# A change to a kernel

A Trainium2 kernel in Tile for eight cores. Each change is traced through the code before it is run; then its result is given, and at the end why.

## The inputs

From the reference program:

~~~python
kernel_name = 'mk_adaln_d1_jaxref_r8_0be8da'
~~~

The reference program's inputs, by name, type and shape, before any split over the cores:

~~~text
L0_attn_x: bfloat16 [8, 512, 128]
L0_attn_pre_norm_w: bfloat16 [128]
L0_attn_conv_w: bfloat16 [128, 1, 4]
L0_attn_conv_b: bfloat16 [128]
L0_attn_w_a: bfloat16 [128, 128]
L0_attn_w_i: bfloat16 [128, 128]
L0_attn_w_v: bfloat16 [128, 128]
L0_attn_out_proj_w: bfloat16 [128, 128]
L0_attn_decay_bias: bfloat16 [128]
L0_attn_ffn_norm_w: bfloat16 [128]
L0_attn_w_gate_up: bfloat16 [1024, 128]
L0_attn_w_down: bfloat16 [128, 512]
L0_ffn_gamma: bfloat16 [128]
L0_ffn_beta: bfloat16 [128]
L0_ffn_Wr: bfloat16 [128, 8]
L0_ffn_br: bfloat16 [8]
L0_ffn_W1: bfloat16 [8, 128, 512]
L0_ffn_b1: bfloat16 [8, 512]
L0_ffn_W2: bfloat16 [8, 512, 128]
L0_ffn_b2: bfloat16 [8, 128]
L0_c: bfloat16 [8, 128]
L0_wmod: bfloat16 [128, 768]
~~~

## The kernel

This version passes the check below. Parts that the changes do not touch are left out, as marked.

~~~python
from contextlib import ExitStack
from concourse import mybir
from concourse.masks import make_identity
from concourse.replica_groups import PhysicalAddress, get_dma_mask_from_physical, logical_to_physical_core_id
F32 = mybir.dt.float32
BF = mybir.dt.bfloat16
ALU = mybir.AluOpType
ACT = mybir.ActivationFunctionType
AX = mybir.AxisListType
ET = mybir.EngineType
ALL = ("core_a", "core_b", "hbm")
LNEXP = "natural_log_exp_and_others"
def input_shard_spec():
    return {"L0_attn_x": (ALL, None, None), "L0_c": (ALL, None)}
def kernel(tc, ins, outs):
    nc = tc.nc
    pe, act, dve, pool, sp = nc.tensor, nc.scalar, nc.vector, nc.gpsimd, nc.sync
    out = outs[0]
    g = lambda k: ins[k][(slice(None),) * len(ins[k].shape)]
    with ExitStack() as es:
        sb = es.enter_context(tc.sbuf_pool(name="sb", bufs=1))
        ps = es.enter_context(tc.psum_pool(name="ps", bufs=1))
        def S(shape, dt, name):
            return sb.tile(shape, dt, name=name)
        def bank(tag, bufs, shape=(128, 512), dt=F32):
            return ps.tile(list(shape), dt, name=tag, tag=tag, bufs=bufs)
        W = lambda: bank("w", 4)
# ... lines 28 to 54 stand in the diff
        load(wo[:], g("L0_attn_out_proj_w"))
        wgu = S([128, 2, 4, 128], BF, "wgu")
        load(wgu[:], g("L0_attn_w_gate_up").rearrange("(h p c) d -> p h c d", h=2, c=4))
        fnw = col("L0_attn_ffn_norm_w")
        wd = S([128, 128, 4], BF, "wd")
        load(wd[:], g("L0_attn_w_down").rearrange("d (p c) -> d p c", c=4))
        w1 = S([128, 8, 128, 4], BF, "w1")
        w2 = S([128, 8, 4, 128], BF, "w2")
        b1 = S([128, 8, 4], BF, "b1")
        def load_w2(lo, hi):
            load(w2[:, lo:hi], g("L0_ffn_W2")[lo:hi].rearrange("e (p c) h -> p e c h", c=4))
        def load_w1(lo, hi):
            load(w1[:, lo:hi], g("L0_ffn_W1")[lo:hi].rearrange("e d (p c) -> d e p c", c=4))
        load_w2(0, 2)
        load(b1[:], g("L0_ffn_b1").rearrange("e (p c) -> p e c", c=4))
        bet = col("L0_ffn_beta")
        load_w1(0, 4)
        load_w1(4, 8)
        load_w2(2, 4)
        load_w2(4, 8)
        gam = col("L0_ffn_gamma")
        wr = S([128, 8], BF, "wr")
        load(wr[:], g("L0_ffn_Wr"))
        b2 = S([8, 128], BF, "b2")
# ... lines 79 to 85 stand in the diff
        dve.memset(junk[:], 0.0)
        ident = S([128, 128], BF, "ident")
        make_identity(nc, ident[:])
        identf = S([128, 128], F32, "identf")
        pool.tensor_copy(identf[:], ident[:])
        eln = S([128, 1], F32, "eln")
        dve.memset(eln[:], 1e-5)
        erm = S([128, 1], F32, "erm")
        dve.memset(erm[:], 1e-6)
        hnT = S([128, 515], BF, "hnT")
        dve.memset(hnT[:, 0:3], 0.0)
        tmask = S([32, 4], F32, "tmask")
        ones1 = S([1, 128], BF, "ones1")
        dve.memset(ones1[:], 1.0)
        mhalf = S([128, 2], F32, "mhalf")
        pool.memset(mhalf[:], -0.5)
        onesc = S([128, 256], F32, "onesc")
# ... lines 103 to 108 stand in the diff
        for ev in every:
            pool.memset(ev[:, 1:8], 0.0)
        def warm(n, cols=256):
            t_ = bank("jk", 1)
            for _ in range(n):
                pe.matmul(t_[:, 0:cols], om[:], junk[:, 0:cols], start=True, stop=True)
        warm(12)
        xs = lambda h, j: x_sb[:, h, j, :]
        mv = S([128, 2, 2, 2], F32, "mv")
        st = S([128, 2, 2, 6], F32, "st")
        lnv = S([128, 2, 2], F32, "lnv")
        rs = S([128, 2, 2], F32, "rs")
        z = S([128, 2, 2, 128], F32, "z")
        ce_ = S([128, 1], F32, "ce_")
        sc_ = S([128, 1], BF, "sc_")
        mod = S([128, 6], F32, "mod")
        sa, ca, ga, sb_, cb, gb = [mod[:, i:i + 1] for i in range(6)]
        def stats(h):
            for j in range(2):
                dve.bn_stats(st[:, h, j, :], xs(h, j))
            for j in range(2):
                dve.bn_aggr(mv[:, h, j, :], st[:, h, j, :])
        def rstd(h):
            act.activation(lnv[:, h], mv[:, h, :, 1], ACT.Ln, bias=eln[:])
# ... lines 133 to 143 stand in the diff
            zps[h] = W()
# ... lines 145 to 169 stand in the diff
            for j in range(2):
                pe.transpose(xtp[:, 256 * h + 128 * j:256 * h + 128 * j + 128], xs(h, j), ident[:])
        mp = W()
        mpb = bank("xo", 2)
        def modcol(i, o):
            one = i in (1, 4)
# ... lines 176 to 231 stand in the diff
        pool.tensor_scalar(sgn[:], sgn[:], -1.0, None, op0=ALU.add)
# ... lines 233 to 264 stand in the diff
        a = S([128, 512], F32, "a")
        ig = S([128, 512], F32, "ig")
        iv = S([128, 512], F32, "iv")
        a2 = S([128, 512], F32, "a2")
        def gate(h, j, q, c0=0):
            for k in range(4):
                pe.matmul(q[:, c0:c0 + 256], wk[:, k, j, :], hnT[:, k + 256 * h:k + 256 * h + 256], start=(k == 0), stop=(k == 3))
            return q
        qa0 = gate(0, 1, W())
        qa1 = gate(1, 1, W())
# ... lines 275 to 290 stand in the diff
        act.activation(HV(a, 0), qa0[:, 0:256], ACT.Sigmoid, bias=bias[:, 1:2])
# ... lines 292 to 304 stand in the diff
        w = S([128, 512], F32, "w_")
        s_ = S([128, 512], F32, "s_")
        rec = S([128, 512], BF, "rec")
        def decay(h):
            for n in range(4):
                if h == 0 and n % 2 == 0:
                    dve.tensor_scalar(HV(ac, n // 2), HV(a, n // 2), 1e-10, None, op0=ALU.max)
                c0 = 256 * h + 64 * n
                dve.tensor_tensor_scan(cd[:, c0:c0 + 64], ac[:, c0:c0 + 64], onesc[:, 0:64], 1e10, op0=ALU.mult, op1=ALU.mult)
        decay(0)
# ... lines 315 to 320 stand in the diff
        wdT = S([128, 4, 128], BF, "wdT")
        wdTc = S([128, 4, 128], BF, "wdTc")
        wgp = [ps.tile([128, 512], BF, name="w", tag="w", bufs=4), ps.tile([128, 512], BF, name="xo", tag="xo", bufs=2)]
        wdp = bank("tr", 1)
# ... lines 325 to 337 stand in the diff
            dve.scalar_tensor_tensor(HV(s_, h), HV(w, h), 1e-4, HV(cd, h), op0=ALU.max, op1=ALU.mult)
        dve.tensor_tensor_scan(HV(rec, 0), HV(ac, 0), HV(s_, 0), 0.0, op0=ALU.mult, op1=ALU.add)
        dve.tensor_tensor_scan(HV(rec, 1), HV(ac, 1), HV(s_, 1), rec[:, 255:256], op0=ALU.mult, op1=ALU.add)
        w2g = S([128, 8, 4, 128], BF, "w2g")
        def scale_w2(es):
            for e in es:
                pool.tensor_tensor(w2g[:, e], w2[:, e], gbb.unsqueeze(1).to_broadcast([128, 4, 128]), op=ALU.mult)
        scale_w2(range(1))
        pool.tensor_copy(betB[:], bet[:].to_broadcast([128, 128]))
        pool.tensor_scalar(rb1[:], b1[:], 0.0, None, op0=ALU.max)
        scale_w2(range(1, 6))
        pool.tensor_copy(gamf[:], gam[:])
        pool.tensor_tensor(csg[:], csb[:], gamf[:], op=ALU.mult)
        sq2 = S([128, 512], BF, "sq2")
        hn2T = S([128, 512], BF, "hn2T")
        x1s, m2, xos = [], [], []
        def xo_pre(h):
            xo = bank("xo", 2)
            xos.append(xo)
            pe.matmul(xo[:, 0:256], dgaC[:], HV(hb, h), start=True, stop=False)
            pe.matmul(xo[:, 0:256], Cm[:], HV(xT, h), start=False, stop=False)
            pe.matmul(xo[:, 0:256], woT[:, 1], HV(rec, h), start=False, stop=False)
        gq = [None, None]
        def g_pre(h):
            q = gq[h] = W() if h else bank("jk", 1)
            pe.matmul(q[:, 0:256], Ng[:], HV(hb, h), start=True, stop=False)
            pe.matmul(q[:, 0:256], N0[:], HV(xT, h), start=False, stop=False)
            pe.matmul(q[:, 0:256], woT[:, 3], HV(rec, h), start=False, stop=False)
        tk = lambda ap, h, j: tj(HV(ap, h))[:, j, :]
        bs = [None]
        def bs_mm(h, lhs, rhs, stop=False):
            for j in range(2):
                t = 2 * h + j
                pe.matmul(bs[0][:, t * 128:(t + 1) * 128], lhs(j), rhs(j), start=False, stop=stop)
        for h in range(2):
            x1s.append(W())
            m2.append(W())
            pe.matmul(x1s[h][:, 0:256], ident[:], HV(hb, h), start=True, stop=False)
        b1ps = bank("jk", 1)
        b1v = b1ps[:, 0:32].rearrange("p (a b) -> p a b", a=8)
        pe.matmul(b1v, ident[:], b1[:], start=True, stop=False)
        def b1mm(es):
# ... lines 380 to 395 stand in the diff
                e, c = ces.pop(0)
                pe.matmul(cp[:, e:e + 1], w2g[:, e, c, :], rb1[:, e, c:c + 1], start=(c == 0), stop=(c == 3))
        rt = S([128, 4], F32, "rt")
        x1c = S([128, 512], F32, "x1c")
        def rms2_stats(h):
# ... lines 401 to 407 stand in the diff
            for c in range(2):
                pe.matmul(m2[h][:, 256 + 128 * c:384 + 128 * c], rt[:, 2 * h + c:2 * h + c + 1].to_broadcast([128, 128]), identf[:], start=True, stop=True)
# ... lines 410 to 436 stand in the diff
        sq3 = S([128, 512], BF, "sq3")
        sqg = S([128, 512], BF, "sqg")
        gB = S([128, 512], BF, "gB")
        hcb = S([128, 512], BF, "hcb")
        zb = S([128, 512], BF, "zb")
        zgg = S([128, 512], F32, "zgg")
        xnT = S([128, 512], BF, "xnT")
        cmp = S([128, 2, 6, 2], F32, "cmp")
        hc, stb = xos, [None, None]
        def xo_down(h, cs):
            for c in cs:
                pe.matmul(xos[h][:, 0:256], wdTc[:, c, :], HV(av[:, c], h), start=False, stop=(c == 3))
        def g_down(h, cs):
            for c in cs:
                pe.matmul(gq[h][:, 0:256], wdN[:, c, :], HV(av[:, c], h), start=False, stop=(c == 3))
        slp = S([128, 2, 256], F32, "slp")
        def glu(h, c):
            gp = W()
            pe.matmul(gp[:, 0:256], wguT[:, 0, c, :], HV(hn2T, h), start=True, stop=True)
            pe.matmul(gp[:, 256:512], wguT[:, 1, c, :], HV(hn2T, h), start=True, stop=True)
            if (h, c) == (0, 0):
                act.activation(slp[:, 0], gp[:, 0:256], ACT.Silu)
                return gp
            sl = sb.tile([128, 256], F32, name="sl", tag="sl", bufs=4)
            act.activation(sl[:], gp[:, 0:256], ACT.Silu)
            dve.tensor_tensor(HV(av[:, c], h), sl[:], gp[:, 256:512], op=ALU.mult)
        gp0 = glu(0, 0)
        glu(0, 1)
        act.copy(slp[:, 1], gp0[:, 256:512])
        pool.tensor_tensor(HV(av[:, 0], 0), slp[:, 0], slp[:, 1], op=ALU.mult)
        glu(0, 2)
# ... lines 468 to 473 stand in the diff
        glu(1, 3)
        scale_w2(range(6, 8))
        dve.tensor_scalar(De[:], cp[:, 16:17], 0.5, 1e-5, op0=ALU.mult, op1=ALU.add)
        def b2_sq(h):
            act.activation(HV(sq3, h), hc[h][:, 0:256], ACT.Square)
            dve.tensor_copy(HV(gB, h), gq[h][:, 0:256])
            act.activation(HV(sqg, h), gq[h][:, 0:256], ACT.Square)
        def b2_stats(h):
            stb[h] = W()
            for i, (src, v) in enumerate(((sq3, om[:, 0:1]), (gB, csm[:]), (sqg, om[:, 0:1]))):
                for c in range(2):
                    k = 256 * h + 128 * c
                    pe.matmul(stb[h][:, 2 * i + c:2 * i + c + 1], src[:, k:k + 128], v, start=True, stop=True)
        def b2_rows(h, dst, k):
            for c in range(2):
                pe.matmul(dst[:, 128 * c:128 * c + 128], cmp[:, h, k, c:c + 1].to_broadcast([128, 128]), identf[:], start=True, stop=True)
        def b2_scales(h):
            A, r3, pB, t, v, r4 = [cmp[:, h, i] for i in range(6)]
            s = stb[h]
            dve.tensor_scalar(A, s[:, 0:2], 1e-5, None, op0=ALU.add)
            pool.tensor_tensor(r3, A, mhalf[:], op=ALU.pow)
            dve.reciprocal(pB, A)
            dve.tensor_tensor(pB, pB, s[:, 4:6], op=ALU.mult)
            dve.tensor_tensor(t, r3, s[:, 2:4], op=ALU.mult)
            dve.scalar_tensor_tensor(v, t, De[:], pB, op0=ALU.add, op1=ALU.add)
            b2_rows(h, s[:, 256:512], 1)
            pool.tensor_tensor(r4, v, mhalf[:], op=ALU.pow)
            dve.scalar_tensor_tensor(HV(zgg, h), HV(gB, h), gamf[:], s[:, 256:512], op0=ALU.mult, op1=ALU.mult)
        def b2_xn(h):
            p4 = W()
            b2_rows(h, p4[:, 0:256], 5)
            dve.scalar_tensor_tensor(HV(xnT, h), HV(zgg, h), csg[:], p4[:, 0:256], op0=ALU.add, op1=ALU.mult)
        def b2_z(h):
            dve.tensor_tensor(HV(zb, h), HV(hcb, h), stb[h][:, 256:512], op=ALU.mult)
        def bs_av(h, c0, c1):
            for c in range(c0, c1):
                bs_mm(h, lambda j: tk(av[:, c], h, j), lambda j: wdT[:, c, :])
        xo_down(0, range(4))
        g_down(0, range(4))
        b2_sq(0)
        xo_down(1, range(3))
        g_down(1, range(3))
        b2_stats(0)
        b2_scales(0)
        xo_down(1, (3,))
        g_down(1, (3,))
        b2_sq(1)
        act.copy(HV(hcb, 0), hc[0][:, 0:256])
        bs[0] = bank("jk", 1)
        pe.matmul(bs[0][:].rearrange("p (a b) -> p a b", a=4), om[:], sgb.unsqueeze(1).to_broadcast([128, 4, 128]), start=True, stop=False)
        bs_mm(0, lambda j: ident[:], lambda j: xs(0, j))
        b2_stats(1)
        bs_mm(1, lambda j: ident[:], lambda j: xs(1, j))
        act.copy(HV(hcb, 1), hc[1][:, 0:256])
        act.preload_act_table_set("exp_and_others")
        bs_av(0, 0, 4)
        b2_xn(0)
        b2_scales(1)
        pe.matmul(cp[:, 48:56], betB[:], wr[:], start=True, stop=True)
        pe.matmul(cp[:, 8:16], b2[:], ident[0:8, 0:8], start=True, stop=True)
        cemm(32)
        brb = S([128, 8], F32, "brb")
        ce = S([128, 8], F32, "ce")
        cb2 = S([128, 8], F32, "cb2")
        tot = S([128, 1], F32, "tot")
        ddT = S([128, 4, 8], F32, "ddT")
        dve.tensor_tensor(brb[:], cp[:, 48:56], br[:], op=ALU.add)
        b2_z(0)
        acc = S([128, 4, 128], F32, "acc")
        dd = S([32, 128], BF, "dd")
        ddd = S([32, 4, 128], BF, "ddd")
        lg = S([128, 4, 8], F32, "lg")
        t8 = S([128, 4, 8], F32, "t8")
        G = S([128, 4, 8], F32, "G")
        mk = S([128, 4, 8], F32, "mk")
        sm = S([128, 4], F32, "sm")
        GT = S([32, 128], BF, "GT")
        bc = lambda ap: ap.to_broadcast([128, 4, 8])
        lp = cp[:, 64:96]
        def logits(h):
# ... lines 554 to 556 left out
        def router(k):
            if k == 0:
                dve.tensor_tensor(lg[:], lp.rearrange("p (a b) -> p a b", a=4), brb[:].unsqueeze(1).to_broadcast([128, 4, 8]), op=ALU.add)
                for t in range(4):
                    dve.max(t8[:, t], lg[:, t])
            elif k == 1:
                dve.tensor_tensor(mk[:], lg[:], bc(t8[:, :, 1:2]), op=ALU.is_ge)
                dve.tensor_tensor(lg[:], lg[:], bc(t8[:, :, 0:1]), op=ALU.subtract)
            elif k == 2:
                act.activation(G[:], lg[:], ACT.Exp)
            elif k == 3:
                dve.reduce_sum(sm[:], G[:], axis=AX.X)
                dve.reciprocal(sm[:], sm[:])
                dve.tensor_tensor(G[:], G[:], mk[:], op=ALU.mult)
                dve.tensor_tensor(G[:], G[:], bc(sm[:].unsqueeze(2)), op=ALU.mult)
# ... lines 572 to 574 left out
        def up_(e, hs, on_dve=(2,), cs=range(4)):
            lo, hi = cols(hs)
            h1 = h1s[e] if e in h1s else sb.tile([128, 4, 512], BF, name="h1", tag="h1", bufs=4)
            for c in cs:
                q = W()
                pe.matmul(q[:, 0:hi - lo], w1[:, e, :, c], xnT[:, lo:hi], start=True, stop=True)
                if c in on_dve:
                    dve.tensor_scalar(h1[:, c, lo:hi], q[:, 0:hi - lo], b1f[:, e, c:c + 1], 0.0, op0=ALU.add, op1=ALU.max)
                else:
                    act.activation(h1[:, c, lo:hi], q[:, 0:hi - lo], ACT.Relu, bias=b1f[:, e, c:c + 1])
            h1s[e] = h1
        ys = {}
        def dn(e, ts, tag=None):
            h1 = h1s[e]
            if tag:
                ys[e] = bank(tag, 2 if tag == "xo" else 1)
# ... lines 591 to 595 left out
        def gating(e, hs):
            y = ys[e]
            for h in hs:
                for j in range(2):
                    t = 2 * h + j
                    dve.scalar_tensor_tensor(osb(t) if e == 7 else acc[:, t], y[:, t * 128:(t + 1) * 128], G[:, t, e:e + 1],
                                             acc[:, t], op0=ALU.mult, op1=ALU.add)
        H0, H1, HB = (0,), (1,), (0, 1)
        def gtr():
            gtp = cp[0:32, 256:384]
            pe.transpose(gtp, G[:].rearrange("p t e -> p (t e)"), identf[:])
            act.copy(GT[:], gtp)
        A, B = (0, 1), (2, 3)
        dve.tensor_copy(ce[:], cp[:, 0:8])
        dve.scalar_tensor_tensor(cb2[:], cp[:, 8:16], gb, ce[:], op0=ALU.mult, op1=ALU.add)
# ... lines 611 to 613 left out
        for h in range(2):
            bs_mm(h, lambda j: tk(hb, h, j), lambda j: dga[:])
            bs_mm(h, lambda j: tk(rec, h, j), lambda j: woT[:, 2])
# ... lines 617 to 620 left out
        for _ in range(6):
            pe.matmul(cp[:, 384:512], om[:], junk[:, 0:128], start=True, stop=True)
        logits(0)
        dve.reduce_sum(tot[:], cb2[:], axis=AX.X)
        dve.tensor_scalar(ddT[:], ce[:].unsqueeze(1).to_broadcast([128, 4, 8]), -1.0, tot[:], op0=ALU.mult, op1=ALU.add)
# ... lines 626 to 631 left out
        dn(0, (0,), "xo")
# ... lines 633 to 636 left out
        pe.transpose(cp[0:32, 128:256], ddT[:].rearrange("p t e -> p (t e)"), identf[:])
        dn(0, (2,))
        router(2)
        act.copy(dd[:], cp[0:32, 128:256])
        pool.tensor_tensor(ddd[:], dd[:].unsqueeze(1).to_broadcast([32, 4, 128]), tmask[:].unsqueeze(2).to_broadcast([32, 4, 128]), op=ALU.mult)
# ... lines 642 to 645 left out
        dn(1, (0,), "xo")
# ... lines 647 to 652 left out
        act.copy(acc[:].rearrange("p a b -> p (a b)"), bs[0][:])
# ... lines 654 to 657 left out
        tag = iter(("jk", "xo", "xo", "tr", "jk", "xo", "xo", "tr", "jk"))
# ... lines 659 to 697 left out
        for (a, b), ev in zip(pieces, every):
            for r0, r1 in ((0, 1), (1, 8)):
                sp.dma_start(out=out[r0:r1].rearrange("b (h p j) d -> p b h (j d)", h=2, j=2)[:, :, a // 2], in_=ev[:, r0:r1, :])
~~~

## The check

Each version is built for the chip and then run in the instruction-level simulator with its race detector on. The run must end, and the outputs must be finite and agree with the reference within bounds. A version can fail by a data race, a semaphore race, a deadlock, NaN or inf, wrong values, a read of memory that it has not written, or a refusal by the build. The simulator fills memory that was never written with NaN and refuses most reads of bytes that still belong to an earlier tile. Tile gives a tile its slot at its first write; tiles of one tag take their slots in the order in which the code first writes them, while other ready work may be reordered; a deadlock over slots is found when the kernel is built. The race detector takes semaphore waits and drains, with what follows from them, as order. Queue order serves between TensorE's matmuls and transposes, except in the row-tile case below; on another engine it does not order a compute instruction's write after an earlier compute instruction's read, whatever the distance. It also counts as data races, when nothing orders them, two engines on one PSUM bank and 32-partition quadrant, reads included; two matmuls from different row tiles of one tiling mode into one bank and quadrant; and two Pool instructions in which different Q7 cores both read or both write the same 16 partitions, the cores being counted from each operand's start partition. A wait on an engine's compute instruction covers its earlier compute instructions. Most reads of SBUF or PSUM bytes last written under another tensor's name are refused, padding included.

## Change 1, to the kernel above

~~~diff
--- before.py
+++ after.py
@@ -28,27 +28,28 @@
         TR = lambda: bank("tr", 1, (128, 512), BF)
         HV = lambda t_, h: t_[:, 256 * h:256 * h + 256]
         es.enter_context(tc.manual_schedule(engines={ET.PE, ET.Activation, ET.DVE, ET.Pool, ET.SP}))
-        def load(t_, src):
-            sp.dma_start(out=t_, in_=src)
-        def col(k):
+        def load(t_, src, q=sp):
+            q.dma_start(out=t_, in_=src)
+        def col(k, q=sp):
             t_ = S([128, 1], BF, "c_" + k)
             src = g(k)
-            load(t_[:], src.rearrange("a d -> d a") if len(src.shape) == 2 else src.rearrange("(d a) -> d a", a=1))
+            load(t_[:], src.rearrange("a d -> d a") if len(src.shape) == 2 else src.rearrange("(d a) -> d a", a=1), q)
             return t_
         x_sb = S([128, 2, 2, 128], BF, "x_sb")
         xv = g("L0_attn_x")[0].rearrange("(h p j) d -> p h j d", p=128, j=2)
         load(x_sb[:, 0], xv[:, 0])
         load(x_sb[:, 1], xv[:, 1])
-        cT = col("L0_c")
         wmod = S([128, 768], BF, "wmod")
-        load(wmod[:, 0:256], g("L0_wmod")[:, 0:256])
+        cw = S([128, 4], BF, "cw")
+        act.preload_act_table_set(LNEXP)
+        cT = col("L0_c", act)
+        load(wmod[:, 0:256], g("L0_wmod")[:, 0:256], act)
+        load(cw[:], g("L0_attn_conv_w").rearrange("d a k -> d (a k)"), act)
+        pnw = col("L0_attn_pre_norm_w", act)
         wq = S([128, 3, 128], BF, "wq")
         for i, k in enumerate(["L0_attn_w_v", "L0_attn_w_a", "L0_attn_w_i"]):
             load(wq[:, i, :], g(k))
         load(wmod[:, 256:768], g("L0_wmod")[:, 256:768])
-        cw = S([128, 4], BF, "cw")
-        load(cw[:], g("L0_attn_conv_w").rearrange("d a k -> d (a k)"))
-        pnw = col("L0_attn_pre_norm_w")
         cvb = col("L0_attn_conv_b")
         dcb = col("L0_attn_decay_bias")
         wo = S([128, 128], BF, "wo")
@@ -79,7 +80,6 @@
         load(b2[:], g("L0_ffn_b2"))
         br = S([128, 8], BF, "br")
         load(br[:], g("L0_ffn_br").rearrange("(a e) -> a e", a=1).to_broadcast([128, 8]))
-        act.preload_act_table_set(LNEXP)
         om = S([128, 128], BF, "om")
         dve.memset(om[:], 1.0 / 128)
         junk = S([128, 512], BF, "junk")
@@ -103,6 +103,8 @@
         pool.memset(onesc[:], 1.0)
         dve.reduce_sum(tmask[:], identf[0:32, 0:32].rearrange("p (t e) -> p t e", t=4), axis=AX.X)
         rb1 = S([128, 8, 4], BF, "rb1")
+        Cm = S([128, 128], BF, "Cm")
+        pool.tensor_tensor(Cm[:], ident[:], om[:], op=ALU.subtract)
         pieces = [(0, 2), (2, 4)]
         every = [S([128, 8, 128 * (b - a)], BF, f"every{a}") for a, b in pieces]
         osb = lambda t: next(ev[:, 0, 128 * (t - a):128 * (t - a) + 128] for ev, (a, b) in zip(every, pieces) if a <= t < b)
@@ -133,11 +135,10 @@
             act.activation(rs[:, h], lnv[:, h], ACT.Exp, scale=-0.5)
         hT = S([128, 512], F32, "hT")
         hb = S([128, 512], BF, "hb")
-        sq = S([128, 512], BF, "sq")
-        lnr = S([128, 512], F32, "lnr")
-        R = S([128, 512], F32, "R")
+        sq = S([128, 2, 2, 128], BF, "sq")
+        rr = S([128, 2, 2], F32, "rr")
         tj = lambda ap: ap.rearrange("d (p j) -> d j p", j=2)
-        zps = [None, None]
+        zps, m1 = [None, None], [None, None]
         def znorm(h, j):
             dve.tensor_scalar(z[:, h, j], xs(h, j), mv[:, h, j, 0:1], rs[:, h, j:j + 1], op0=ALU.subtract, op1=ALU.mult)
         def ztr(h):
@@ -145,25 +146,34 @@
             for j in range(2):
                 pe.transpose(zps[h][:, j * 128:(j + 1) * 128], z[:, h, j], identf[:])
         def hmod(h):
+            act.activation(sq[:, h].rearrange("d j p -> d (j p)"), zps[h][:, 0:256], ACT.Square, scale=ca, bias=sa)
             dve.tensor_scalar(tj(HV(hT, h)), zps[h][:, 0:256].rearrange("d (j p) -> d j p", j=2), ca, sa, op0=ALU.mult, op1=ALU.add)
-        def rms(h, src, dst, eps, lnt, Rt):
-            mp_ = W()
-            pe.matmul(mp_[:, 0:256], om[:], HV(dst, h), start=True, stop=True)
-            act.activation(HV(lnt, h), mp_[:, 0:256], ACT.Ln, bias=eps[:])
-            act.activation(HV(Rt, h), HV(lnt, h), ACT.Exp, scale=-0.5)
-        stats(0)
-        stats(1)
-        act.activation(lnv[:, 0], mv[:, 0, :, 1], ACT.Ln, bias=eln[:])
+        def rms1_stats(h):
+            m1[h] = W()
+            for j in range(2):
+                pe.matmul(m1[h][:, j:j + 1], sq[:, h, j], om[:, 0:1], start=True, stop=True)
+            act.activation(rr[:, h], m1[h][:, 0:2], ACT.Ln, bias=erm[:])
+        def rms1_rows(h):
+            for j in range(2):
+                pe.matmul(tj(HV(m1[h], 1))[:, j], rr[:, h, j:j + 1].to_broadcast([128, 128]), identf[:], start=True, stop=True)
+            dve.tensor_tensor(hnT[:, 3 + 256 * h:259 + 256 * h], HV(hT, h), HV(m1[h], 1), op=ALU.mult)
+        for j in range(2):
+            dve.bn_stats(st[:, 0, j, :], xs(0, j))
+        for j in range(2):
+            dve.bn_aggr(mv[:, 0, j, :], st[:, 0, j, :])
         act.activation(ce_[:], cT[:], ACT.Exp, scale=-1.0)
-        act.activation(rs[:, 0], lnv[:, 0], ACT.Exp, scale=-0.5)
+        rstd(0)
+        dve.bn_stats(st[:, 1, 0, :], xs(1, 0))
+        dve.bn_stats(st[:, 1, 1, :], xs(1, 1))
+        dve.tensor_scalar(ce_[:], ce_[:], 1.0, None, op0=ALU.add)
+        dve.bn_aggr(mv[:, 1, 0, :], st[:, 1, 0, :])
+        dve.reciprocal(ce_[:], ce_[:])
+        dve.bn_aggr(mv[:, 1, 1, :], st[:, 1, 1, :])
         rstd(1)
-        dve.tensor_scalar(ce_[:], ce_[:], 1.0, None, op0=ALU.add)
-        znorm(0, 0)
-        dve.reciprocal(ce_[:], ce_[:])
-        znorm(0, 1)
         dve.tensor_tensor(sc_[:], ce_[:], cT[:], op=ALU.mult)
-        znorm(1, 0)
-        znorm(1, 1)
+        for h in range(2):
+            for j in range(2):
+                znorm(h, j)
         xT = S([128, 512], BF, "xT")
         xtp = ps.tile([128, 512], BF, name="xo", tag="xo", bufs=2)
         for h in range(2):
@@ -176,56 +186,46 @@
             pe.matmul(o, wmod[:, 128 * i:128 * i + 128], sc_[:], start=True, stop=not one)
             if one:
                 pe.matmul(o, ones1[:], ones1[:, 0:1], start=False, stop=True)
-        ztr(0)
         for i in range(2):
             modcol(i, mp[:, i:i + 1])
-        dve.tensor_copy(mod[:, 0:2], mp[:, 0:2])
+        act.copy(mod[:, 0:2], mp[:, 0:2])
+        ztr(0)
         wqp = TR()
         for j in range(3):
             pe.transpose(wqp[:, j * 128:(j + 1) * 128], wq[:, j, :], ident[:])
         ztr(1)
-        hmod(0)
-        hmod(1)
-        for i in range(2, 6):
-            modcol(i, mpb[:, i:i + 1])
-        warm(5)
         wqT = S([128, 3, 128], BF, "wqT")
-        act.copy(xT[:].rearrange("d (h p j) -> d h j p", h=2, j=2), xtp[:].rearrange("d (h j p) -> d h j p", h=2, j=2))
         act.copy(wqT[:].rearrange("p a b -> p (a b)"), wqp[:, 0:384])
-        act.activation(HV(sq, 0), HV(hT, 0), ACT.Square)
-        act.activation(HV(sq, 1), HV(hT, 1), ACT.Square)
-        mp_ = [W(), W()]
-        for h in range(2):
-            pe.matmul(mp_[h][:, 0:256], om[:], HV(sq, h), start=True, stop=True)
-            warm(2)
-        act.activation(HV(lnr, 0), mp_[0][:, 0:256], ACT.Ln, bias=erm[:])
-        act.activation(HV(lnr, 1), mp_[1][:, 0:256], ACT.Ln, bias=erm[:])
-        act.activation(HV(R, 0), HV(lnr, 0), ACT.Exp, scale=-0.5)
-        act.activation(HV(R, 1), HV(lnr, 1), ACT.Exp, scale=-0.5)
-        act.preload_act_table_set("sigmoid_and_others")
         scw = S([128, 4], F32, "scw")
         dve.tensor_tensor(scw[:], cw[:], pnw[:].to_broadcast([128, 4]), op=ALU.mult)
         wk = S([128, 4, 3, 128], BF, "wk")
-        def taps(k):
-            dve.tensor_scalar(wk[:, k].rearrange("p a b -> p (a b)"), wqT[:].rearrange("p a b -> p (a b)"), scw[:, k:k + 1], None, op0=ALU.mult)
+        def taps(j):
+            for k in range(4):
+                dve.tensor_scalar(wk[:, k, j, :], wqT[:, j, :], scw[:, k:k + 1], None, op0=ALU.mult)
+        hmod(0)
+        hmod(1)
+        rms1_stats(0)
+        rms1_stats(1)
+        act.activation(rr[:], rr[:], ACT.Exp, scale=-0.5)
+        act.preload_act_table_set("sigmoid_and_others")
+        for i in range(2, 6):
+            modcol(i, mpb[:, i:i + 1])
         dve.tensor_copy(mod[:, 2:6], mpb[:, 2:6])
-        for k in range(4):
-            taps(k)
-        woT = S([128, 4, 128], BF, "woT")
-        wot0 = bank("tr", 1)
-        pe.matmul(wot0[:, 0:128], wo[:], ident[:], start=True, stop=True)
-        dve.tensor_copy(woT[:, 0], wot0[:, 0:128])
+        taps(1)
         bias = S([128, 3], F32, "bias")
         bp = W()
         for j in range(3):
             pe.matmul(bp[:, j:j + 1], wqT[:, j, :], cvb[:], start=True, stop=True)
-        warm(3)
-        for h in range(2):
-            dve.tensor_tensor(hnT[:, 3 + 256 * h:259 + 256 * h], HV(hT, h), HV(R, h), op=ALU.mult)
-        Cm = S([128, 128], BF, "Cm")
-        pool.tensor_tensor(Cm[:], ident[:], om[:], op=ALU.subtract)
-        for h in range(2):
-            pool.tensor_copy(HV(hb, h), HV(hT, h))
+        dve.tensor_copy(bias[:], bp[:, 0:3])
+        dve.tensor_tensor(bias[:, 1:2], bias[:, 1:2], dcb[:], op=ALU.add)
+        warm(2)
+        rms1_rows(0)
+        warm(2)
+        rms1_rows(1)
+        taps(2)
+        taps(0)
+        act.copy(xT[:].rearrange("d (h p j) -> d h j p", h=2, j=2), xtp[:].rearrange("d (h j p) -> d h j p", h=2, j=2))
+        woT = S([128, 4, 128], BF, "woT")
         sgn = S([128, 2], F32, "sgn")
         m2 = mod[:, 2:6:3]
         pool.tensor_scalar(sgn[:], m2, 0.0, 2.0, op0=ALU.is_ge, op1=ALU.mult)
@@ -233,32 +233,26 @@
         pool.tensor_tensor(m2, m2, sgn[:], op=ALU.mult)
         pool.tensor_scalar(m2, m2, 0.25, None, op0=ALU.max)
         pool.tensor_tensor(m2, m2, sgn[:], op=ALU.mult)
-        gbc = S([128, 2, 128], BF, "gbc")
-        gs = S([128, 2], F32, "gs")
+        gs = S([128, 2], BF, "gs")
         pool.tensor_copy(gs[:, 0:1], gb)
         pool.tensor_tensor(gs[:, 1:2], gb, sb_, op=ALU.mult)
+        sbc = S([128, 1], BF, "sbc")
+        pool.tensor_copy(sbc[:], sb_)
+        Mcb = S([128, 128], BF, "Mcb")
+        pool.tensor_scalar(Mcb[:], Cm[:], cb, None, op0=ALU.mult)
+        dga = S([128, 128], BF, "dga")
+        dgaC = S([128, 128], BF, "dgaC")
+        pool.tensor_scalar(dgaC[:], Cm[:], ga, None, op0=ALU.mult)
+        pool.tensor_scalar(dga[:], ident[:], ga, None, op0=ALU.mult)
         gc = S([128, 1], F32, "gc")
         pool.tensor_tensor(gc[:], gb, cb, op=ALU.mult)
-        sbc = S([128, 1], BF, "sbc")
-        pool.tensor_copy(sbc[:], sb_)
         fnwf = S([128, 1], F32, "fnwf")
-        pool.tensor_copy(fnwf[:], fnw[:])
         gamf = S([128, 1], F32, "gamf")
         betB = S([128, 128], BF, "betB")
         b1f = S([128, 8, 4], F32, "b1f")
-        dga = S([128, 128], BF, "dga")
-        dgaC = S([128, 128], BF, "dgaC")
-        dve.tensor_copy(bias[:], bp[:, 0:3])
-        dve.tensor_tensor(bias[:, 1:2], bias[:, 1:2], dcb[:], op=ALU.add)
-        dve.tensor_scalar(dga[:], ident[:], ga, None, op0=ALU.mult)
-        dve.tensor_scalar(dgaC[:], Cm[:], ga, None, op0=ALU.mult)
-        dve.tensor_copy(gbc[:], gs[:].unsqueeze(2).to_broadcast([128, 2, 128]))
-        Mcb = S([128, 128], BF, "Mcb")
-        dve.tensor_scalar(Mcb[:], Cm[:], cb, None, op0=ALU.mult)
         N0 = S([128, 128], BF, "N0")
         Ng = S([128, 128], BF, "Ng")
         wdN = S([128, 4, 128], BF, "wdN")
-        cs16 = S([128, 1], BF, "cs16")
         csm = S([128, 1], BF, "csm")
         De = S([128, 1], F32, "De")
         csg = S([128, 1], F32, "csg")
@@ -275,16 +269,17 @@
         qi0 = gate(0, 2, W())
         qi1 = gate(1, 2, W())
         gp = bank("xo", 2)
-        pe.matmul(gp[:, 0:128], gbc[:, 0], ident[:], start=True, stop=True)
-        pe.matmul(gp[:, 128:256], gbc[:, 1], ident[:], start=True, stop=True)
+        for i in range(2):
+            pe.matmul(gp[:, 128 * i:128 * i + 128], gs[:, i:i + 1].to_broadcast([128, 128]), ident[:], start=True, stop=True)
         pe.matmul(gp[:, 256:257], Cm[:], sbc[:], start=True, stop=True)
+        pe.matmul(gp[:, 384:512], Cm[:], Mcb[:], start=True, stop=True)
+        qv = bank("tr", 1)
+        for h in range(2):
+            gate(h, 0, qv, 256 * h)
         wop = bank("xo", 2)
-        pe.matmul(wop[:, 384:512], Cm[:], Mcb[:], start=True, stop=True)
-        qv = bank("tr", 1)
-        for h in range(2):
-            gate(h, 0, qv, 256 * h)
-        pe.matmul(wop[:, 0:128], wo[:], dgaC[:], start=True, stop=True)
-        pe.matmul(wop[:, 128:256], wo[:], dga[:], start=True, stop=True)
+        pe.matmul(wop[:, 0:128], wo[:], ident[:], start=True, stop=True)
+        pe.matmul(wop[:, 128:256], wo[:], dgaC[:], start=True, stop=True)
+        pe.matmul(wop[:, 256:384], wo[:], dga[:], start=True, stop=True)
         gpa = S([128, 257], BF, "gpa")
         gbb, sgb = gpa[:, 0:128], gpa[:, 128:256]
         csb = S([128, 1], F32, "csb")
@@ -292,13 +287,8 @@
         act.activation(HV(a, 1), qa1[:, 0:256], ACT.Sigmoid, bias=bias[:, 1:2])
         act.activation(HV(ig, 0), qi0[:, 0:256], ACT.Sigmoid, bias=bias[:, 2:3])
         act.activation(HV(ig, 1), qi1[:, 0:256], ACT.Sigmoid, bias=bias[:, 2:3])
+        act.copy(N0[:], gp[:, 384:512])
         act.copy(gpa[:], gp[:, 0:257])
-        act.copy(csb[:], gp[:, 256:257])
-        act.copy(cs16[:], gp[:, 256:257])
-        act.activation(csm[:], gp[:, 256:257], ACT.Copy, scale=2.0 / 128)
-        act.copy(N0[:], wop[:, 384:512])
-        act.activation(Ng[:], wop[:, 384:512], ACT.Copy, scale=ga)
-        pe.matmul(wop[:, 256:384], wo[:], Ng[:], start=True, stop=True)
         act.preload_act_table_set("sqrt_and_others")
         ac = S([128, 512], F32, "ac")
         cd = S([128, 512], F32, "cd")
@@ -315,6 +305,12 @@
         decay(1)
         for h in range(2):
             pool.tensor_tensor(HV(a2, h), HV(a, h), HV(a, h), op=ALU.mult)
+        pool.tensor_scalar(Ng[:], N0[:], ga, None, op0=ALU.mult)
+        for h in range(2):
+            pool.tensor_copy(HV(hb, h), HV(hT, h))
+        pool.tensor_copy(fnwf[:], fnw[:])
+        pool.tensor_copy(csb[:], gpa[:, 256:257])
+        pool.tensor_scalar(csm[:], gpa[:, 256:257], 2.0 / 128, None, op0=ALU.mult)
         for h in range(2):
             dve.scalar_tensor_tensor(HV(iv, h), HV(qv, h), bias[:, 0:1], HV(ig, h), op0=ALU.add, op1=ALU.mult)
         wguT = S([128, 2, 4, 128], BF, "wguT")
@@ -325,13 +321,21 @@
         for hf in range(2):
             for c in range(4):
                 pe.transpose(wgp[hf][:, c * 128:(c + 1) * 128], wgu[:, hf, c, :], ident[:])
+        pe.matmul(wop[:, 384:512], wo[:], Ng[:], start=True, stop=True)
         warm(4)
         for c in range(4):
             pe.matmul(wdp[:, c * 128:(c + 1) * 128], wd[:, :, c], dgaC[:], start=True, stop=True)
         for h in range(2):
             act.activation(HV(w, h), HV(a2, h), ACT.Sqrt, scale=-1.0, bias=1.0)
-        act.copy(woT[:, 1:4].rearrange("p a b -> p (a b)"), wop[:, 0:384])
-        act.copy(wdTc[:].rearrange("p a b -> p (a b)"), wdp[:])
+        act.copy(woT[:].rearrange("p a b -> p (a b)"), wop[:])
+        def wgu_ev(h):
+            act.activation(wguT[:, h].rearrange("p a b -> p (a b)"), wgp[h][:], ACT.Copy, scale=fnwf[:])
+        wgu_ev(0)
+        wdp3 = bank("xo", 2)
+        for c in range(4):
+            pe.matmul(wdp3[:, c * 128:(c + 1) * 128], wd[:, :, c], Ng[:], start=True, stop=True)
+        wgu_ev(1)
+        act.copy(wdN[:].rearrange("p a b -> p (a b)"), wdp3[:])
         for h in range(2):
             dve.scalar_tensor_tensor(HV(cd, h), HV(cd, h), 1.0, HV(iv, h), op0=ALU.min, op1=ALU.mult)
         for h in range(2):
@@ -380,16 +384,8 @@
             for e in es:
                 for c in range(4):
                     pe.matmul(b1v[:, e, c:c + 1], w1[:, e, :, c], bet[:], start=False, stop=False)
-        b1mm(range(5))
-        wdp2 = bank("tr", 1)
-        for c in range(4):
-            pe.matmul(wdp2[:, c * 128:(c + 1) * 128], wd[:, :, c], dga[:], start=True, stop=True)
-        b1mm(range(5, 6))
-        act.copy(wdT[:].rearrange("p a b -> p (a b)"), wdp2[:])
+        b1mm(range(4))
         pe.matmul(x1s[0][:, 0:256], woT[:, 0], HV(rec, 0), start=False, stop=True)
-        wdp3 = bank("tr", 1)
-        for c in range(4):
-            pe.matmul(wdp3[:, c * 128:(c + 1) * 128], wd[:, :, c], Ng[:], start=True, stop=True)
         ces = [(e, c) for e in range(8) for c in range(4)]
         def cemm(n):
             for _ in range(n):
@@ -401,7 +397,6 @@
             for c in range(2):
                 k = 256 * h + 128 * c
                 pe.matmul(m2[h][:, c:c + 1], sq2[:, k:k + 128], om[:, 0:1], start=True, stop=True)
-            act.copy(HV(x1c, h), x1s[h][:, 0:256])
             act.activation(rt[:, 2 * h:2 * h + 2], m2[h][:, 0:2], ACT.Sqrt, bias=erm[:])
         def rms2_rows(h):
             dve.reciprocal(rt[:, 2 * h:2 * h + 2], rt[:, 2 * h:2 * h + 2])
@@ -410,27 +405,28 @@
         def rms2_apply(h):
             dve.tensor_tensor(HV(hn2T, h), HV(x1c, h), m2[h][:, 256:512], op=ALU.mult)
         act.activation(HV(sq2, 0), x1s[0][:, 0:256], ACT.Square)
-        b1mm(range(6, 8))
-        pe.matmul(b1ps[:, 0:32], ones1[:], junk[0:1, 0:32], start=False, stop=True)
+        act.copy(HV(x1c, 0), x1s[0][:, 0:256])
         rms2_stats(0)
-        act.copy(b1f[:], b1v)
         pe.matmul(x1s[1][:, 0:256], woT[:, 0], HV(rec, 1), start=False, stop=True)
         act.activation(HV(sq2, 1), x1s[1][:, 0:256], ACT.Square)
+        dve.tensor_copy(wdTc[:].rearrange("p a b -> p (a b)"), wdp[:])
         xo_pre(0)
-        g_pre(0)
+        rms2_rows(0)
         rms2_stats(1)
+        act.copy(HV(x1c, 1), x1s[1][:, 0:256])
         act.preload_act_table_set("silu_and_others")
-        def wgu_ev(h):
-            dve.tensor_scalar(wguT[:, h].rearrange("p a b -> p (a b)"), wgp[h][:], fnwf[:], None, op0=ALU.mult)
-        wgu_ev(0)
-        rms2_rows(0)
-        wgu_ev(1)
         rms2_rows(1)
         rms2_apply(0)
+        b1mm(range(4, 8))
+        pe.matmul(b1ps[:, 0:32], ones1[:], junk[0:1, 0:32], start=False, stop=True)
+        act.copy(b1f[:], b1v)
+        wdp2 = bank("tr", 1)
+        for c in range(4):
+            pe.matmul(wdp2[:, c * 128:(c + 1) * 128], wd[:, :, c], dga[:], start=True, stop=True)
         rms2_apply(1)
-        dve.tensor_copy(wdN[:].rearrange("p a b -> p (a b)"), wdp3[:])
+        dve.tensor_copy(wdT[:].rearrange("p a b -> p (a b)"), wdp2[:])
         cp = bank("tr", 1)
-        pe.matmul(cp[:, 16:17], csm[:].to_broadcast([128, 128]), cs16[:], start=True, stop=True)
+        pe.matmul(cp[:, 16:17], csm[:].to_broadcast([128, 128]), gpa[:, 256:257], start=True, stop=True)
         dgc = S([128, 128], BF, "dgc")
         dve.tensor_scalar(dgc[:], ident[:], gc[:], None, op0=ALU.mult)
         av = S([128, 4, 512], BF, "av")
@@ -468,6 +464,7 @@
         glu(0, 3)
         glu(1, 0)
         xo_pre(1)
+        g_pre(0)
         glu(1, 1)
         g_pre(1)
         glu(1, 2)
~~~

### Trace

1. Hunks in order.
 - Loads: `load` and `col` gain a queue argument. `cT`, `wmod[:, 0:256]`, `cw` and `pnw` go on the ACT queue, and the LNEXP preload moves up.
 - `Cm` moves up, still on Pool.
 - First norm: `lnr` and `R` go, `sq` becomes [128,2,2,128], and `rr` and `m1` (tag "w") come in. Statistics per token are broadcast by PE.
 - Order: `modcol(0..1)` before `ztr(0)`, `mod[:, 0:2]` copied by ACT, taps per j, and the `xT` copy late.
 - `gbc` and `cs16` go. `gs` is BF, and `dga`, `dgaC`, `Mcb`, `Ng`, `csb` and `csm` are made on Pool.
 - `gp` takes N0 in 384:512, and `wop` holds all four `woT` blocks.
 - `wgu_ev` moves to ACT, `wdp3` moves to tag "xo", and `wot0` goes.
 - The rms2 part is reordered, the `wdTc` and `wdT` copies go to DVE, and `g_pre(0)` moves after `glu(1, 0)`.

2. Is every moved load written before its reader? `act.activation(ce_[:], cT[:], ACT.Exp, scale=-1.0)` follows the DMA of `cT` as a traced dependency. `scw` reads `cw` and `pnw`, both loaded above it. `load` has `q=sp` as default, so the other calls keep SP. The Trainium skill's DMA page lists SP and ACT as the HWDGE issuers, so a plain copy from ACT is legal.

3. Tag "w", four slots, by first write: mp, zps0, zps1, m1[0], m1[1], bp, qa0, qa1, qi0, qi1, wgp[0], x1s[0], x1s[1], m2[0], m2[1], then the glu tiles.
 - The fifth, m1[1], needs mp, which `act.copy(mod[:, 0:2], mp[:, 0:2])` frees, ahead of the Squares on ACT.
 - bp needs zps0, freed by `hmod(0)`: the ACT Square and the DVE `hT` write.
 - qa0 takes zps1's slot. qa1, qi0 and qi1 take those of bp, m1[0] and m1[1], freed by the `bias` copy and the two `hnT` products, all earlier on DVE than anything the gates feed.
 - m2[1] needs one of wgp[0], x1s[0], x1s[1] or m2[0]. `wgu_ev(0)` now stands before all of rms2 on ACT, and `act.copy(HV(x1c, 0), ...)` also precedes.
 No reader that frees a slot waits on the tile that needs that slot.

4. Tag "xo", two slots: xtp, mpb, gp, wop, wgp[1], wdp3, xos[0], xos[1]. Could the late `xT` copy block gp? On ACT it stands after the sigmoid preload and before the Sigmoids, and it waits only for the transposes. PE therefore reaches gp with xtp released. wop needs mpb, read by `dve.tensor_copy(mod[:, 2:6], ...)`. wgp[1] needs gp, read by the N0 and gpa copies, both before Sqrt on ACT.
 wdp3 needs wop, whose last write is `pe.matmul(wop[:, 384:512], wo[:], Ng[:], ...)` and whose only reader is the `woT` copy. On ACT that copy precedes `wgu_ev(0)`, and on PE the Ng matmul precedes wdp3. Ng comes from Pool after a2, and a2 needs only the Sigmoids. The chain has no backward edge. xos[0] and xos[1] then follow `wgu_ev(1)` and the `wdN` copy.

5. Tag "tr", one slot: wqp, qv, wdp, wdp2, cp. wqp is freed by the `wqT` copy and qv by the two `iv` operations on DVE. wdp is freed by `dve.tensor_copy(wdTc...)`, placed ahead of `rms2_rows(0)`. On DVE it follows `rec` and waits only for PE's wdp matmuls. PE first writes wdp2 after `b1mm(range(4, 8))`, whose preceding `rms2_rows(1)` needs reciprocals after that copy. wdp2 is freed by the `wdT` copy after `rms2_apply(1)`, whose PE rows are already issued. cp comes next, so this tag closes too.

6. Tag "jk", one slot: the warms have no readers. b1ps opens before `b1mm(range(4))`, is closed by the `junk` matmul, and is read by `act.copy(b1f[:], b1v)`. If g_pre(0) had stayed at its old place, it would have come before that copy. It now stands after `glu(1, 0)`, later on PE than the close of b1ps. bs[0] follows the reads in `b2_sq(0)`. No "jk" tile is first written between the opening and close of b1ps.

7. Values of the new norm. zps columns are (j p), and `sq[:, h]` is flattened as (j p), so `sq[:, h, j]` holds 128 tokens of parity j. Its product with `om[:, 0:1]` puts the mean square of token p at partition p, column j. Ln with `erm`, then Exp with scale -0.5, gives the inverse root.
 In `rms1_rows`, the broadcast of `rr[:, h, j:j+1]` against `identf` gives out[m, n] = rr[n], written at columns 256 + 2n + j, which matches hT's (p j) order. Case h=1, j=1, n=127 lands at 511, the last column. Both operands are F32.
 Do repeated `start=True` calls in one bank lose data? The Trainium skill's PSUM page says first_mm clears the bits and not the data, and no group is held open there.

8. Bank accesses. ACT Square and DVE both read zps[h], and ACT Ln reads m1[h] before PE writes its upper half. Tile orders a same-bank pair of different engines; moreover the rows depend on Exp, which follows Ln. `hnT` has one PSUM input. Its writes cover 3 to 258 and 259 to 514, while gate h=0 reads up to 258 and h=1 up to 514. Columns 0 to 2 are memset, so no column is unwritten.

9. The Pool moves. Do any touch PSUM? `Ng` reads N0, `csb` and `csm` read gpa, `Mcb` and `dgaC` read Cm, and `dga` reads ident: all SBUF, all starting at partition 0, so each core keeps its 16 partitions. `dga` and `dgaC` stand after the clamps on `m2`, so ga is final. `fnwf` is written on Pool before `wgu_ev` reads it. ACT Copy with a [128,1] scale was already used for the old Ng.

10. Algebra. `wop` blocks ident, dgaC, dga and Ng map to `woT` 0 to 3, as before. N0 is still Cm against Mcb. Ng scales rows by ga, now after one extra BF rounding. `csb` now passes through BF, a relative error near 2^-9. The old `gbc` was already BF, so BF `gs` is no coarser for the 128-wide rows. `gpa[:, 256:257]` replaces `cs16` with the same BF value.

11. Accumulation groups in rms2. b1ps is open while x1s, xo_pre and m2 matmuls run, each in its own bank, so no clear reaches it. gq[0] opens at the moved `g_pre(0)` and is extended by `g_down(0, ...)` after it. wdN is read first in `g_down`, well after its copy on ACT.

12. Weighing. No fault is found. The riskiest new accesses are the strided row writes into m1[h], closed by the matching `tj` order, and wdp3 in "xo", closed by the `woT` copy ahead of `wgu_ev(0)`. Residual risk lies in the extra BF roundings and in the length of the slot chains. The forecast is a pass.

Verdict before the run: it passes the check (chance of passing: 83 in 100).

### Result

The version passed the check.

## Why change 1 passed

A near version deadlocked:

~~~text
concourse.bass_interp.DeadlockException: Deadlock detected!
Tile xo_415 (needed by I-421, InstMatmult from kernel.py::322) is waiting for a slot of tag 'xo' (without tag= or offset=, a tile's tag is its name) of pool 'ps' (bufs=2); all of that tag's slots are held by xo_361, xo_375.
If the tiles on a line above must be live at the same time, raise bufs= for their tag or give some of them another tag.
Core 0, ins I-422, InstMatmult from kernel.py::322 deadlocked waiting for instruction I-421, InstMatmult from kernel.py::322 to start in instruction I-422
[cut]
~~~

From that version to this one:

~~~diff
--- before.py
+++ after.py
@@ -254,5 +254,4 @@
         Ng = S([128, 128], BF, "Ng")
         wdN = S([128, 4, 128], BF, "wdN")
-        cs16 = S([128, 1], BF, "cs16")
         csm = S([128, 1], BF, "csm")
         De = S([128, 1], F32, "De")
@@ -311,4 +310,6 @@
             pool.tensor_copy(HV(hb, h), HV(hT, h))
         pool.tensor_copy(fnwf[:], fnw[:])
+        pool.tensor_copy(csb[:], gpa[:, 256:257])
+        pool.tensor_scalar(csm[:], gpa[:, 256:257], 2.0 / 128, None, op0=ALU.mult)
         for h in range(2):
             dve.scalar_tensor_tensor(HV(iv, h), HV(qv, h), bias[:, 0:1], HV(ig, h), op0=ALU.add, op1=ALU.mult)
@@ -335,7 +336,4 @@
             pe.matmul(wdp3[:, c * 128:(c + 1) * 128], wd[:, :, c], Ng[:], start=True, stop=True)
         wgu_ev(1)
-        act.copy(csb[:], gp[:, 256:257])
-        act.copy(cs16[:], gp[:, 256:257])
-        act.activation(csm[:], gp[:, 256:257], ACT.Copy, scale=2.0 / 128)
         act.copy(wdN[:].rearrange("p a b -> p (a b)"), wdp3[:])
         for h in range(2):
@@ -429,5 +427,5 @@
         dve.tensor_copy(wdT[:].rearrange("p a b -> p (a b)"), wdp2[:])
         cp = bank("tr", 1)
-        pe.matmul(cp[:, 16:17], csm[:].to_broadcast([128, 128]), cs16[:], start=True, stop=True)
+        pe.matmul(cp[:, 16:17], csm[:].to_broadcast([128, 128]), gpa[:, 256:257], start=True, stop=True)
         dgc = S([128, 128], BF, "dgc")
         dve.tensor_scalar(dgc[:], ident[:], gc[:], None, op0=ALU.mult)
~~~

The tight place is tag "xo" with two slots. By first write its tiles run `xtp`, `mpb`, `gp`, `wop`, `wgp[1]`, `wdp3`, so `wgp[1]` can start only when `gp` is released. Here `gp` is last read by `act.copy(N0[:], gp[:, 384:512])` and `act.copy(gpa[:], gp[:, 0:257])`, both issued on ACT ahead of the Sqrt and of `wgu_ev`. `csb` and `csm` are then made by Pool from `gpa[:, 256:257]` in SBUF, and the later matmul takes `gpa[:, 256:257]` too.

The near version kept three ACT reads of `gp[:, 256:257]` (`csb`, `cs16`, `csm`) after `wgu_ev(1)`. ACT is in order, and `wgu_ev(1)` reads `wgp[1]`. So `wgp[1]` waited for `gp`, and the release of `gp` waited behind a read of `wgp[1]`. `wop` could not give way either: its last write, the matmul with `Ng`, comes after the transposes on PE. The `woT` copy, which reads `wop` and stands on ACT ahead of `wgu_ev(0)`, was therefore stuck too, and with it every later ACT instruction.

The message gives `xo_415`, needed by I-421, with `xo_361` and `xo_375` holding the slots. Its line 322 falls on the `pe.transpose(wgp[hf]...)` line of that version, so `xo_415` is `wgp[1]`; the holders are `gp` and `wop`, the two "xo" tiles first written on PE just before it, since neither could be released. The rule is the slot rule given with the check and in the message.

On a chip. No chip run of this version is shown, and a pass in the simulator leaves that open.

The trace in hindsight. The forecast was right. Step 4 decided it: it lists the first writes on "xo" and closes the slot of `gp` with "read by the N0 and gpa copies, both before Sqrt on ACT", which is what the near version broke. Step 9 adds that `csb` and `csm` read `gpa`. The pass settles, for the simulator, the doubts of step 12: the BF rounding of `csb` and `Ng` stays within the check's bounds, and the slot chains of "w", "xo", "tr" and "jk" have no cycle. Step 12 ranked the row writes and `wdp3` as riskiest, while the near failure lay at the slot of `gp`.

To carry over. When evacuations of a PSUM tile are moved along an in-order engine, find the tile that takes its slot and check that every last read of the old tile is issued before that engine's first read of the new one, and before anything on that engine that waits for work queued behind the new tile's first write (here the `woT` copy).
